# A change to a kernel

A Trainium2 kernel in raw Bass. Each change is traced through the code before it is run; then its result is given, and at the end why.

## The inputs

The reference program's inputs, by name, type and shape:

~~~text
x: float32 [8, 128, 256]
fside_S2_0: float32 [128]
ctx_2048: float32 [8, 128, 256]
L0_attn_W_q: float32 [256, 256]
L0_attn_W_kv: float32 [256, 256]
L0_attn_W_o: float32 [256, 256]
L0_xattn_k: float32 [16, 256]
L0_ffn_W1: float32 [8, 256, 512]
L0_ffn_b1: float32 [8, 512]
L0_ffn_W2: float32 [8, 512, 512]
L0_ffn_b2: float32 [8, 512]
L0_ffn_W3: float32 [8, 512, 256]
L0_ffn_b3: float32 [8, 256]
L0_ffn_Wg: float32 [256, 8]
L0_ffn_bg: float32 [8]
L1_attn_Wqa: float32 [256, 192]
L1_attn_Wqb: float32 [192, 2048]
L1_attn_Wkva: float32 [256, 128]
L1_attn_Wkvb: float32 [64, 3072]
L1_attn_Wo: float32 [2048, 256]
L1_xattn_wq: float32 [256, 256]
L1_xattn_bq: float32 [256]
L1_xattn_wkv: float32 [512, 256]
L1_xattn_bkv: float32 [512]
L1_xattn_wp: float32 [256, 256]
L1_xattn_bp: float32 [256]
L1_ffn_w_gate: float32 [1024, 256]
L1_ffn_w_up: float32 [1024, 256]
L1_ffn_w_down: float32 [256, 1024]
~~~

## The kernel

This version passes the check below. Parts that the changes do not touch are left out, as marked.

~~~python
from contextlib import ExitStack
import numpy as np
import concourse.bass as bass
from concourse import mybir
P = 128
NT = 8
D = 256
DC = D // P
NE = 8
FH = 512
FC = FH // P
CH = 8
# ... lines 13 to 17 left out
QL = 192
# ... lines 19 to 21 left out
ROUND = 12582912.0
# ... lines 23 to 63 left out
    parts["before"] = np.tile(np.tril(np.ones((NE, NE))).reshape(1, -1), (P, 1))
# ... lines 65 to 71 left out
def decoder_kernel(nc, a, out):
    with ExitStack() as ctx:
        named = {}
        def sem(name):
            if name not in named:
                named[name] = ctx.enter_context(nc.semaphore(name))
            return named[name]
# ... lines 79 to 112 left out
        fsd = sb("fsd", [P, 2, 4])
# ... lines 114 to 138 left out
        xn = sb("xn", [P, NT, D], F32, sx)
# ... lines 140 to 207 left out
        eqf = sb("eqf", [P, 4, D], F32)
        eqi = sb("eqi", [P, 4, D], BF16)
# ... lines 210 to 231 left out
        xi = sb("xi", [P, NT, D], BF16, s56)
# ... lines 233 to 242 left out
        q5T, q5r = xnT, xn
# ... lines 244 to 249 left out
        oq = sb("oq", [P, 2, D], F32, s5)
        oi = sb("oi", [P, 2, D], BF16, s5)
# ... lines 252 to 260 left out
        fq = sb("fq", [P, 2, 1024], F32, s6)
        fhi = sb("fhi", [P, 2, 1024], BF16, s6)
# ... lines 263 to 291 left out
        def _(sp):
# ... lines 293 to 378 left out
            with sp.Fori(0, NT) as t:
                sp.wait_ge(sem("x6_added"), t + 3)
# ... lines 381 to 383 left out
        def _(pool):
# ... lines 385 to 426 left out
            for t in range(NT):
                for r in range(2):
                    pool.indirect_dma_start(xs[:, :], bass.IndirectOffsetOnAxis(ap=pos[:, r, t:t + 1], axis=0), xn[:, t, :], None).then_inc(sem("scattered"), 16)
# ... lines 430 to 474 left out
            pool.wait_ge(sem("xi_ready"), 1)
# ... lines 476 to 481 left out
        def _(act):
# ... lines 483 to 682 left out
            def ternary_rounded(k):
                act.wait_ge(sem("w6_scale"), 1)
                nc.scalar.activation(fw[:, k, :], fw[:, k, :], ACT.Copy, bias=ROUND, scale=fws[:, 3, k:k + 1]).then_inc(sem("w6_rounded"), 1)
# ... lines 686 to 732 left out
            for t in range(SCALED_BY_VECTOR, NT):
                nc.scalar.activation(xn[:, t, :], xn[:, t, :], ACT.Copy, bias=ROUND, scale=xsc[:, 2, t:t + 1]).then_inc(sem("xn_scaled"), 1)
# ... lines 735 to 740 left out
            def rounded(i, u):
                act.wait_ge(sem("f_step"), i * 10 + (5 * u + 5))
                nc.scalar.activation(fq[:, u, :], fh[:, u, :], ACT.Copy, bias=ROUND, scale=fsd[:, u, 2:3]).then_inc(sem("fq_ready"), 1)
# ... lines 744 to 758 left out
        def _(dve):
            own = [0]
            def then(ins):
                own[0] += 1
                ins.then_inc(sem("dve_own"), 1)
                dve.wait_ge(sem("dve_own"), own[0])
# ... lines 765 to 779 left out
            def normalise(s, n, lo, hi):
# ... lines 781 to 788 left out
                for t in range(lo, hi):
                    nc.vector.tensor_scalar(xn[:, t, :], x[:, t, :], mv[:, t, 0:1], rs[:, t, 1:2], ALU.subtract, ALU.mult).then_inc(sem("xn_ready"), 1)
# ... lines 791 to 836 left out
            for k in range(4):
                two = slice(2 * k, 2 * k + 2)
                dve.wait_ge(sem("xn_ready"), NT + 2 * k + 2)
                nc.vector.scalar_tensor_tensor(wsk[:, two, :], xn[:, two, :], skip[:, 0:1], cx[:, two, :],
# ... lines 841 to 903 left out
            then(nc.vector.tensor_scalar(tl[:, 0, :], tl[:, 0, :], ROUND, None, ALU.add))
            then(nc.vector.tensor_scalar(tl[:, 0, :], tl[:, 0, :], -ROUND, None, ALU.add))
            then(nc.vector.tensor_tensor(tri[:], cst["before"].rearrange("p (e f) -> p e f", e=NE), tl[:, 0, :].unsqueeze(1).to_broadcast([P, NE, NE]), ALU.mult))
            then(nc.vector.tensor_reduce(tl[:, 1, :], tri[:], AX.X, ALU.add))
            then(nc.vector.tensor_tensor(tl[:, 2, :], tl[:, 1, :], tl[:, 0, :], ALU.subtract))
            then(nc.vector.tensor_scalar(tl[:, 2, :], tl[:, 2, :], float(SLOTS), -1.0, ALU.mult, ALU.add))
            then(nc.vector.tensor_tensor(sel[:], rank, pre[:, 0:NT, :], ALU.add))
            then(nc.vector.tensor_tensor(sel[:], sel[:], tl[:, 2, :].unsqueeze(1).to_broadcast([P, NT, NE]), ALU.add))
            burst(nc.vector.tensor_tensor(pick[:, r], pick[:, r], sel[:], ALU.mult) for r in range(2))
            burst(nc.vector.tensor_reduce(posf[:, r], pick[:, r], AX.X, ALU.add) for r in range(2))
            nc.vector.tensor_copy(pos[:], posf[:]).then_inc(sem("route_ready"), 1)
            then(nc.vector.tensor_tensor(eidg[:], cst["iota"].unsqueeze(2).to_broadcast([P, 16, NE - 1]),
                                         tl[:, 1, 0:NE - 1].unsqueeze(1).to_broadcast([P, 16, NE - 1]), ALU.is_ge))
            then(nc.vector.tensor_reduce(eidf[:], eidg[:], AX.X, ALU.add))
            nc.vector.tensor_copy(eid[:], eidf[:]).then_inc(sem("route_ready"), 1)
            def split_low(k):
                cols = slice(2048 * (k % 2), 2048 * (k % 2) + 2048)
                dve.wait_ge(sem("w_hi"), k - POOL_HALVES + 1)
                nc.vector.tensor_tensor(wsp[:, k // 2, 1, cols], wraw[:, k % 2, :], wsp[:, k // 2, 0, cols], ALU.subtract).then_inc(sem("w_split_dve"), 1)
            for k in range(10, 14):
                split_low(k)
            for k in range(4):
                dve.wait_ge(sem("gate_psum"), k + 6)
                xt = x[:, 2 * k:2 * k + 2, :].rearrange("p t d -> p (t d)")
                nc.vector.tensor_tensor(xt, xt, bank[k][:], ALU.add).then_inc(sem("b3_added"), 1)
            split_low(14)
            split_low(15)
            dve.wait_ge(sem("b3_added"), 4)
            dve.sem_inc(sem("h2_lo"), CREDIT)
            dve.sem_inc(sem("xgT_split"), 1)
            def split_rows(i, u):
                dve.wait_ge(sem("xgT_psum"), i * 2 + (u + 1))
                nc.vector.tensor_copy(xgT[:, u, 0].rearrange("p c n -> p (c n)"), bank[6][:]).then_inc(sem("xgT_hi"), 1)
                dve.wait_ge(sem("xgT_hi"), i * 2 + (u + 1))
                nc.vector.tensor_tensor(xgT[:, u, 1].rearrange("p c n -> p (c n)"), bank[6][:], xgT[:, u, 0].rearrange("p c n -> p (c n)"),
                                        ALU.subtract).then_inc(sem("xgT_split"), 1)
            def split_hidden(layer, i, u):
                h = h1 if layer == 1 else h2
                for p in range(2):
                    n = i * 4 + (2 * u + p)
                    hi = h[:, 0, 2 * p:2 * p + 2, :].rearrange("p f n -> p (f n)")
                    dve.wait_ge(sem(f"h{layer}_f32"), n + (1 + CREDIT))
                    nc.vector.tensor_copy(hi, hf[:, p, :]).then_inc(sem("h_hi"), 1)
                    dve.wait_ge(sem("h_hi"), i * 8 + (4 * u + 2 * layer + p - 1))
                    nc.vector.tensor_tensor(h[:, 1, 2 * p:2 * p + 2, :].rearrange("p f n -> p (f n)"), hf[:, p, :], hi, ALU.subtract).then_inc(sem(f"h{layer}_lo"), 1)
            split_rows(0, 0)
            split_rows(0, 1)
            split_hidden(1, 0, 0)
            with dve.Fori(0, ET // 2 - 1) as i:
                for u in range(2):
                    split_hidden(2, i, u)
                    split_hidden(1, i + u, 1 - u)
                    split_rows(i + 1, u)
            last = ET // 2 - 1
            split_hidden(2, last, 0)
            split_hidden(1, last, 1)
            split_rows(last + 1, 0)
            split_hidden(2, last, 1)
            split_hidden(1, last + 1, 0)
            split_hidden(2, last + 1, 0)
            def add_experts(i):
                for t in range(2 * i, 2 * i + 2):
                    for r in range(2):
                        dve.wait_ge(sem(f"gathered{i}"), 16 * 4)
                        add = nc.vector.scalar_tensor_tensor(x[:, t, :], yg[:, t, r, :], top[:, t, r:r + 1], x[:, t, :], ALU.mult, ALU.add)
                        if r:
                            add.then_inc(sem("x3_added"), 1)
                            stats(4, t)
                        else:
                            then(add)
            def add_tile(i, u):
                dve.wait_ge(sem("out4_psum"), i * 2 + (u + 1))
                xt = x[:, bass.ds(i * 2 + u, 1), :].rearrange("p t d -> p (t d)")
                nc.vector.tensor_tensor(xt, xt, bank[7][:, 0:D], ALU.add).then_inc(sem("x4_added"), 1)
            def project_head(p):
                dve.wait_ge(sem("o_psum"), p + 1)
                heads = bank[1][:].rearrange("p (h d) -> p h d", h=H4)
                then(nc.vector.reciprocal(i5[:, p % 2, :].unsqueeze(2), heads[:, :, 16:17]))
                nc.vector.tensor_tensor(o5[:, p % 2, :].rearrange("p (h d) -> p h d", h=H4), heads[:, :, 0:16],
                                        i5[:, p % 2, :].unsqueeze(2).to_broadcast([P, H4, 16]), ALU.mult).then_inc(sem("o5_read"), 1)
                dve.wait_ge(sem("o5_read"), p + 1)
            def project_rest(p):
                then(nc.vector.tensor_reduce(osc[:, p, 0:1], o5[:, p % 2, :], AX.X, ALU.max, apply_absolute_value=True))
# ... lines 987 to 996 stand in the diff
                sn_ = cst["sin"].rearrange("p (f two) -> p f two", two=2)
                turned = rk[:, 1].rearrange("p (f two) -> p f two", two=2)
                dve.wait_ge(sem("kvn_psum"), i * 2 + (u + 1))
                nc.vector.tensor_copy(kvr[:, u, 0:64], kv[:, 0:64]).then_inc(sem("rk_step"), 1)
                nc.vector.tensor_tensor(rk[:, 0], kv[:, 64:128], cst["cos"], ALU.mult).then_inc(sem("rk_step"), 1)
                for two in range(2):
                    nc.vector.tensor_tensor(turned[:, :, two], pe_[:, :, 1 - two], sn_[:, :, two], ALU.mult).then_inc(sem("rk_step"), 1)
                dve.wait_ge(sem("rk_step"), i * 8 + (4 * u + 4))
                nc.vector.tensor_tensor(kvr[:, u, 64:128], rk[:, 0], rk[:, 1], ALU.add).then_inc(sem("kvr_ready"), 1)
            dve.sem_inc(sem("s4_masked"), 2)
            dve.sem_inc(sem("pT_ready"), 2)
            dve.sem_inc(sem("x4_added"), 1)
            for i in range(NT // 2):
                add_experts(i)
                normalise(4, 4 + i, 2 * i, 2 * i + 2)
                if i >= 2:
                    rope_k(0, i - 2)
            def scales(dst_scale, dst_inverse, largest, floor):
                then(nc.vector.tensor_scalar(dst_scale, largest, 1.0 / 127.0, 1e-8 if floor else EPS, ALU.mult, ALU.max if floor else ALU.add))
                then(nc.vector.reciprocal(dst_inverse, dst_scale))
            def quantise_weights(part):
                ew4 = ew[:].rearrange("p w c n -> p (w c) n")
                if part == 0:
                    dve.wait_ge(sem("w5_loaded"), 112)
                    then(nc.vector.tensor_reduce(esc[:, 0, :], ew4, AX.X, ALU.max, apply_absolute_value=True))
                    scales(esc[:, 1, :], esc[:, 2, :], esc[:, 0, :], True)
                elif part == 1:
                    for k in range(4):
                        if k >= DC:
# ... lines 1026 to 1033 stand in the diff
                u, g = steps[j]
                dve.wait_ge(sem("exp_ready"), i * 8 + (j + 1))
                nc.vector.reciprocal(rinv[:, u, 4 * g:4 * g + 4], rsum[:, u, 4 * g:4 * g + 4]).then_inc(sem("r4_ready"), 1)
            def pair4(i, after):
                for j, (u, g) in enumerate(steps):
                    hs = slice(4 * g, 4 * g + 4)
                    dve.wait_ge(sem("s4_psum"), i * 8 + (j + 1))
                    nc.vector.scalar_tensor_tensor(sm[:, u, hs, :], bank[5 + g % 2][:].rearrange("p (h n) -> p h n", h=4), S4, causal,
                                                   ALU.mult, ALU.add).then_inc(sem("s4_masked"), 1)
                    dve.wait_ge(sem("s4_masked"), i * 8 + (j + 3))
                    nc.vector.tensor_reduce(nm[:, u, hs], sm[:, u, hs, :], AX.X, ALU.max, negate=True).then_inc(sem("nm_ready"), 1)
                    if j >= 2:
                        invert(i, j - 2)
                    if j >= 3:
                        copy_pT(i, j - 3)
                invert(i, 6)
                invert(i, 7)
                for j in range(5, 8):
                    copy_pT(i, j)
                if after is None:
                    for t in range(NT - 2):
                        stats(5, t)
                quantise_weights(i)
                for u in range(2):
                    if after is not None:
                        rope_k(after, u)
                    add_tile(i, u)
            def copy_pT(i, j):
                u, g = steps[j]
                dve.wait_ge(sem("pt4_psum"), i * 8 + (j + 1))
                nc.vector.tensor_copy(pT[:, u, 4 * g:4 * g + 4, :].rearrange("p h n -> p (h n)"), bank[3 + g % 2][:]).then_inc(sem("pT_ready"), 1)
            for i in range(NT // 2):
# ... lines 1066 to 1072 stand in the diff
                dve.sem_inc(sem("xn_scaled" if s == 6 else "scale5_ready"), 1)
                burst(nc.vector.tensor_scalar(xn[:, t, :], xn[:, t, :], xsc[:, 2, t:t + 1], ROUND, ALU.mult, ALU.add)
# ... lines 1075 to 1086 stand in the diff
                dve.wait_ge(sem("prep5_act"), half + 11)
                dve.wait_ge(sem("prep5_psum"), k + 9)
                nc.vector.tensor_tensor(q5r[:, 2 * k:2 * k + 2, :].rearrange("p t s -> p (t s)"), bank[(2, 3, 6, 7)[k]][:],
                                        sx5[:, 4 * half:4 * half + 4, :].rearrange("p t s -> p (t s)"), ALU.mult).then_inc(sem("q5r_ready"), 1)
            dve.wait_ge(sem("prep5_pool"), 3)
            for k in range(4):
                dve.wait_ge(sem("prep5_psum"), k + 13)
                nc.vector.tensor_tensor(vpad[:, 2 * k:2 * k + 2, :, 0:16], bank[(4, 5, 0, 1)[k]][:].rearrange("p (t h d) -> p t h d", t=2, d=16),
                                        bv5[:].rearrange("p (h d) -> p h d", d=16).unsqueeze(1).to_broadcast([P, 2, H4, 16]), ALU.add).then_inc(sem("v5_ready"), 1)
            def most(p):
                for r in range(4):
                    dve.wait_ge(sem("s5_psum"), 4 * p + r + 1)
                    if r == 0 and p >= 2:
                        dve.wait_ge(sem("nT_ready"), p - 1)
                    nc.vector.tensor_reduce(n4[:, p % 2, 32 * r:32 * r + 4], bank[r][:].rearrange("p (h n) -> p h n", h=4), AX.X, ALU.max,
                                            negate=True).then_inc(sem("n5_ready"), 1)
            def add_output5(p):
                dve.wait_ge(sem("out5_psum"), p + 1)
                if p >= 2:
                    dve.wait_ge(sem("x5_added"), p - 1)
                nc.vector.scalar_tensor_tensor(ot[:, p % 2, :], bank[3][:, 0:D], osc[:, p, 1:2], ewb[:], ALU.mult, ALU.mult).then_inc(sem("ot_ready"), 1)
            def ternary(w):
                dve.wait_ge(sem("w6_rounded"), w + 1)
                then(nc.vector.tensor_scalar(fi[:, w, :], fw[:, w, :], -ROUND, 1.0, ALU.add, ALU.min))
                nc.vector.tensor_scalar(fi[:, w, :], fi[:, w, :], -1.0, None, ALU.max).then_inc(sem("w6_ternary"), 1)
            dve.wait_ge(sem("prep5_pool"), 2)
            dve.wait_ge(sem("prep5_act"), 10)
            for p in range(NT + 2):
                if p < NT:
                    most(p)
                if p >= 2:
                    add_output5(p - 2)
                if 1 <= p <= NT:
                    project_head(p - 1)
                    project_rest(p - 1)
                if p == 2:
                    dve.wait_ge(sem("w6_psum"), 1)
                    then(nc.vector.tensor_scalar(fws[:, 2, :], bank[2][:, 0:3], 1.0 / (1024 * D), EPS, ALU.mult, ALU.add))
                    nc.vector.reciprocal(fws[:, 3, :], fws[:, 2, :]).then_inc(sem("w6_scale"), 1)
                if 4 <= p < 7:
                    ternary(p - 4)
# ... lines 1128 to 1134 stand in the diff
            def scales6(i, u):
                nc.vector.tensor_copy(fsn[:, u, :], fsg[:, bass.ds(i * 2 + u, 1), :].rearrange("p t w -> p (t w)")).then_inc(sem("fsn_ready"), 1)
            def gated(i, u):
                def step(n, ins):
                    ins.then_inc(sem("f_step"), 1)
                    dve.wait_ge(sem("f_step"), i * 10 + (5 * u + n))
                dve.wait_ge(sem("fsn_ready"), i * 2 + (u + 1))
                dve.wait_ge(sem("gu_psum"), i * 4 + (2 * u + 2))
                for k in range(2):
                    dve.wait_ge(sem("silu_ready"), i * 4 + (2 * u + k + 1))
                    ins = nc.vector.scalar_tensor_tensor(fh[:, u, 512 * k:512 * k + 512], bank[4 + k][:], fsn[:, u, 1:2], fg[:, u, 512 * k:512 * k + 512],
                                                         ALU.mult, ALU.mult)
                    step(k + 1, ins)
                step(3, nc.vector.tensor_reduce(fsd[:, u, 0:1], fh[:, u, :], AX.X, ALU.max, apply_absolute_value=True))
                step(4, nc.vector.tensor_scalar(fsd[:, u, 1:2], fsd[:, u, 0:1], 1.0 / 127.0, EPS, ALU.mult, ALU.add))
# ... lines 1150 to 1161 stand in the diff
            scales6(0, 0)
            scales6(0, 1)
            gated(0, 0)
            scales6(1, 0)
            gated(0, 1)
            quantised(0, 0)
            with dve.Fori(0, last - 1) as i:
                for u in range(2):
                    scales6(i + 1 + u, 1 - u)
                    gated(i + 1, u)
                    add_down(i, u)
                    quantised(i + u, 1 - u)
            scales6(last, 1)
            gated(last, 0)
            add_down(last - 1, 0)
            quantised(last - 1, 1)
            gated(last, 1)
            add_down(last - 1, 1)
            quantised(last, 0)
            quantised(last, 1)
            add_down(last, 0)
            add_down(last, 1)
        @block.tensor
        def _(pe):
            ident = cst["ident"]
            def transposes(s):
                for half in range(2):
                    for c in range(DC):
                        pe.wait_ge(sem("xn_ready"), NT * (s - 1) + 4 * half + 4)
                        for k in range(4):
                            last = nc.tensor.transpose(bank[2 * half + c][:, P * k:P * k + P], xn[:, 4 * half + k, P * c:P * c + P], ident)
                        last.then_inc(sem("xnT_psum"), 1)
            def all_xnT(s):
                pe.wait_ge(sem("xnT_act"), 2 * s)
                pe.wait_ge(sem("xnT_dve"), 2 * s)
            pe.wait_ge(sem("const_loaded"), 32)
            pe.wait_ge(sem("w1_loaded"), 48)
            for oc in range(DC):
                for dc in range(DC):
                    last = nc.tensor.transpose(bank[4][:, D * oc + P * dc:D * oc + P * dc + P], wo[:, dc, P * oc:P * oc + P], ident)
            last.then_inc(sem("prep1_psum"), 1)
            for ic in range(DC):
                for w, src in enumerate((wq, wkv)):
                    for oc in range(DC):
                        last = nc.tensor.matmul(bank[5 + ic][:, D * w:D * w + D], src[:, oc, P * ic:P * ic + P],
                                                cst["fourier"][:, D * oc:D * oc + D], start=(oc == 0), stop=(oc == DC - 1))
                last.then_inc(sem("prep1_psum"), 1)
            transposes(1)
            all_xnT(1)
            pe.wait_ge(sem("prep1_ready"), 3)
            for t in range(NT):
                if t >= 4:
                    pe.wait_ge(sem("qk_ready"), t - 3)
                for c in range(DC):
                    last = nc.tensor.matmul(bank[t % 4][:], xnT[:, c, t, :], toF[:, c, :], start=(c == 0), stop=(c == DC - 1))
                last.then_inc(sem("qk_psum"), 1)
            pe.wait_ge(sem("prep1_ready"), 1)
            for part in range(3):
                dst = (bank[7][:, 0:D], bank[7][:, D:2 * D], bank[4][:, 0:D])[part]
                for oc in range(DC):
                    last = nc.tensor.matmul(dst, cst["inverse"][:, 384 * oc + P * part:384 * oc + P * part + P], woT[:, oc, :],
                                            start=(oc == 0), stop=(oc == DC - 1))
                if part:
                    last.then_inc(sem("prep1_psum"), 1)
            pe.wait_ge(sem("prep1_ready"), 5)
            def attention_out(t):
                pe.wait_ge(sem("products_ready"), t + 1)
                if t >= 4:
                    pe.wait_ge(sem("x1_added"), t - 3)
                for j in range(4):
                    last = nc.tensor.matmul(bank[t % 4][:, 0:D], pr[:, t % 2, j, :], toO[:, min(j, 2), :], start=(j == 0), stop=(j == 3))
                last.then_inc(sem("attn_psum"), 1)
            for t in range(NT):
                b = bank[4 + t % 4]
                pe.wait_ge(sem("qkn_ready"), 2 * t + 2)
                if t >= 4:
                    pe.wait_ge(sem("kqT_ready"), t - 3)
                for part in range(2):
                    nc.tensor.matmul(b[:, P * part:P * part + P], qk[:, t, D + P * part:D + P * part + P], cst["upper"], start=True, stop=True)
                for part in range(2):
# ... lines 1242 to 1380 left out
            def turn_pair(i):
                pe.wait_ge(sem("xn_ready"), 3 * NT + 2 * i + 2)
                for c in range(DC):
                    for k in range(2):
                        last = nc.tensor.transpose(bank[3 + i][:, 2 * P * c + P * k:2 * P * c + P * k + P], xn[:, 2 * i + k, P * c:P * c + P], ident)
# ... lines 1386 to 1544 left out
            def turn_x(s):
                pe.wait_ge(sem("xi_ready"), s - 4)
                for c in range(DC):
                    b16 = bank[c + (4 if s == 5 else 0)][:].bitcast(BF16)
                    for t in range(NT):
                        last = nc.tensor.transpose(b16[:, P * t:P * t + P], xi[:, t, P * c:P * c + P], identb[:])
# ... lines 1551 to 1556 left out
            pe.wait_ge(sem("eqi_ready"), 1)
            b16 = bank[6][:].bitcast(BF16)
            for w in range(2):
                for ic in range(DC):
                    for oc in range(DC):
                        at = 512 * w + D * ic + P * oc
                        last = nc.tensor.transpose(b16[:, at:at + P], eqi[:, 2 * w + oc, P * ic:P * ic + P], identb[:])
# ... lines 1564 to 1634 left out
            def turn_o5(p):
                pe.wait_ge(sem("oi_ready"), p + 1)
                b16 = bank[5][:, 0:P].bitcast(BF16)
                for c in range(DC):
                    last = nc.tensor.transpose(b16[:, P * c:P * c + P], oi[:, p % 2, P * c:P * c + P], identb[:])
# ... lines 1640 to 1694 left out
            def down(i, u):
                pe.wait_ge(sem("fhi_ready"), i * 2 + (u + 1))
                b16 = bank[6][:].bitcast(BF16)
                for c in range(8):
                    last = nc.tensor.transpose(b16[:, P * c:P * c + P], fhi[:, u, P * c:P * c + P], identb[:])
                last.then_inc(sem("fhT_psum"), 1)
                pe.wait_ge(sem("fhT_ready"), i * 2 + (u + 1))
                pe.wait_ge(sem("x6_added"), i * 2 + (u + 2))
# ... lines 1703 to 1718 left out
def kernel(**inputs):
# ... lines 1720 to 1740 left out
    low = rope[P:QL].transpose(1, 0, 2, 3).reshape(P, 1, 8, 64)
    host["wqb_rope"] = np.ascontiguousarray(np.concatenate([rope[0:P], low], 1).reshape(P, 3 * 8 * 64))
# ... lines 1743 to 1752 left out
~~~

## The check

Each version is built for the chip and then run in the instruction-level simulator with its race detector on. The run must end, and the outputs must be finite and agree with the reference within bounds. A version can fail by a data race, a semaphore race, a deadlock, NaN or inf, wrong values, a read of memory that it has not written, or a refusal by the build. The simulator fills memory that was never written with NaN and refuses most reads of bytes that still belong to an earlier tile. The race detector takes semaphore waits and drains, with what follows from them, as order. Queue order serves between TensorE's matmuls and transposes, except in the row-tile case below; on another engine it does not order a compute instruction's write after an earlier compute instruction's read, whatever the distance. It also counts as data races, when nothing orders them, two engines on one PSUM bank and 32-partition quadrant, reads included; two matmuls from different row tiles of one tiling mode into one bank and quadrant; and two Pool instructions in which different Q7 cores both read or both write the same 16 partitions, the cores being counted from each operand's start partition. A wait on an engine's compute instruction covers its earlier compute instructions. Most reads of SBUF or PSUM bytes last written under another tensor's name are refused, padding included.

## Change 1, to the kernel above

~~~diff
--- before.py
+++ after.py
@@ -987,10 +987,9 @@
                 then(nc.vector.tensor_scalar(osc[:, p, 1:2], osc[:, p, 0:1], 1.0 / 127.0, 1e-8, ALU.mult, ALU.max))
                 then(nc.vector.reciprocal(osc[:, p, 2:3], osc[:, p, 1:2]))
                 then(nc.vector.tensor_scalar(oq[:, p % 2, :], o5[:, p % 2, :], osc[:, p, 2:3], ROUND, ALU.mult, ALU.add))
-                then(nc.vector.tensor_scalar(oq[:, p % 2, :], oq[:, p % 2, :], -ROUND, 127.0, ALU.add, ALU.min))
                 if p >= 2:
                     dve.wait_ge(sem("oiT_psum"), p - 1)
-                nc.vector.tensor_scalar(oi[:, p % 2, :], oq[:, p % 2, :], -127.0, None, ALU.max).then_inc(sem("oi_ready"), 1)
+                nc.vector.tensor_scalar(oi[:, p % 2, :], oq[:, p % 2, :], -ROUND, None, ALU.add).then_inc(sem("oi_ready"), 1)
             def rope_k(i, u):
                 kv = bank[0][:, P:2 * P]
                 pe_ = kv[:, 64:128].rearrange("p (f two) -> p f two", two=2)
@@ -1026,8 +1025,7 @@
                             then(nc.vector.tensor_scalar(ediag[:, k - DC, :], cst["ident"], esc[:, 1, k:k + 1], None, ALU.mult))
                         then(nc.vector.tensor_scalar(eqf[:, k, :], ew4[:, k, :], esc[:, 2, k:k + 1], ROUND, ALU.mult, ALU.add))
                 elif part == 2:
-                    then(nc.vector.tensor_scalar(eqf[:], eqf[:], -ROUND, 127.0, ALU.add, ALU.min))
-                    nc.vector.tensor_scalar(eqi[:], eqf[:], -127.0, None, ALU.max).then_inc(sem("eqi_ready"), 1)
+                    nc.vector.tensor_scalar(eqi[:], eqf[:], -ROUND, None, ALU.add).then_inc(sem("eqi_ready"), 1)
             causal = cst["causal"].unsqueeze(1).to_broadcast([P, 4, P])
             steps = [(u, g) for u in range(2) for g in range(4)]
             def invert(i, j):
@@ -1066,7 +1064,7 @@
                 pair4(i, i + 1 if i + 1 < NT // 2 else None)
             nc.vector.tensor_tensor(bkm[:], bk5[:].unsqueeze(2).to_broadcast([P, DC, 2]), cst["parity"].unsqueeze(1).to_broadcast([P, DC, 2]), ALU.mult).then_inc(sem("bkm_ready"), 1)
             layernorm(5)
-            def quantise_x(s, low):
+            def quantise_x(s):
                 dve.wait_ge(sem("xn_ready"), NT * s)
                 then(nc.vector.tensor_reduce(xsc[:, 0, :], xn[:], AX.X, ALU.max, apply_absolute_value=True))
                 scales(xsc[:, 1, :], xsc[:, 2, :], xsc[:, 0, :], s == 5)
@@ -1075,12 +1073,11 @@
                       for t in range(SCALED_BY_VECTOR if s == 6 else NT))
                 if s == 6:
                     dve.wait_ge(sem("xn_scaled"), 1 + NT - SCALED_BY_VECTOR)
-                then(nc.vector.tensor_scalar(xn[:], xn[:], -ROUND, 127.0, ALU.add, ALU.min))
-                nc.vector.tensor_scalar(xi[:], xn[:], low, None, ALU.max).then_inc(sem("xi_ready"), 1)
+                nc.vector.tensor_scalar(xi[:], xn[:], -ROUND, None, ALU.add).then_inc(sem("xi_ready"), 1)
             def xiT_copy(s):
                 dve.wait_ge(sem("xiT_psum"), 2 * (s - 5) + 2)
                 nc.vector.tensor_copy(xiT[:, 1].rearrange("p t s -> p (t s)"), bank[5 if s == 5 else 1][:].bitcast(BF16)).then_inc(sem("xiT_ready"), 1)
-            quantise_x(5, -127.0)
+            quantise_x(5)
             xiT_copy(5)
             for k in range(4):
                 half, c = k // 2, k % 2
@@ -1128,7 +1125,7 @@
             for t in range(NT - 2):
                 stats(6, t)
             layernorm(6)
-            quantise_x(6, -128.0)
+            quantise_x(6)
             burst(nc.vector.tensor_scalar(fsg[:, :, w], xsc[:, 1, :], fws[:, 2, w:w + 1], None, ALU.mult) for w in range(2))
             xiT_copy(6)
             dve.sem_inc(sem("x6_added"), 2)
@@ -1150,12 +1147,12 @@
                 nc.vector.reciprocal(fsd[:, u, 2:3], fsd[:, u, 1:2]).then_inc(sem("f_step"), 1)
             def quantised(i, u):
                 dve.wait_ge(sem("fq_ready"), i * 2 + (u + 1))
+                dve.wait_ge(sem("x6_added"), i * 2 + (u + 1))
                 nc.vector.tensor_scalar(fsd[:, u, 3:4], fsd[:, u, 1:2], fws[:, 2, 2:3], None, ALU.mult).then_inc(sem("fq_step"), 1)
-                nc.vector.tensor_scalar(fq[:, u, :], fq[:, u, :], -ROUND, 127.0, ALU.add, ALU.min).then_inc(sem("fq_step"), 1)
-                dve.wait_ge(sem("fq_step"), i * 4 + (2 * u + 2))
-                nc.vector.tensor_scalar(fhi[:, u, :], fq[:, u, :], -128.0, None, ALU.max).then_inc(sem("fhi_ready"), 1)
+                nc.vector.tensor_scalar(fhi[:, u, :], fq[:, u, :], -ROUND, None, ALU.add).then_inc(sem("fhi_ready"), 1)
             def add_down(i, u):
                 dve.wait_ge(sem("down_psum"), i * 2 + (u + 1))
+                dve.wait_ge(sem("fq_step"), i * 2 + (u + 1))
                 xt = x[:, bass.ds(i * 2 + u, 1), :].rearrange("p t d -> p (t d)")
                 nc.vector.scalar_tensor_tensor(xt, bank[7][:, 0:D], fsd[:, u, 3:4], xt, ALU.mult, ALU.add).then_inc(sem("x6_added"), 1)
             last = NT // 2 - 1
~~~

### Trace

1. The diff, hunk by hunk.
- Hunk 1, `project_rest`: drops the in-place `then()` on `oq`; `oi` becomes `oq - ROUND`. Touches `oq`, `oi`, `dve_own`, `oi_ready`.
- Hunk 2, `quantise_weights` part 2: drops the in-place `then()` on `eqf`; `eqi` becomes `eqf - ROUND`.
- Hunks 3 to 5, `quantise_x`: loses `low` and the in-place `then()` on `xn`; `xi` becomes `xn - ROUND`; both calls are adjusted.
- Hunk 6, `quantised`: gains a wait `x6_added >= i*2+u+1`, loses the in-place op on `fq` and the `fq_step` wait. `add_down` gains a wait `fq_step >= i*2+u+1`.

2. Values: can a scaled value leave [-127, 127] without the clamps? The largest value comes from `ALU.max, apply_absolute_value=True`, and the scale is `max(largest/127, 1e-8)` or `largest/127 + EPS`. So |value × inverse| is at most 127 times (1 + a few fp32 roundings). Adding `ROUND` = 1.5·2^23 rounds to an integer, and 127.0001 rounds to 127. Subtracting `ROUND` is exact, and integers up to 127 are exact in bf16. For `fq`, `rounded` uses `scale=fsd[:, u, 2:3]`, the inverse built from the same `fh` row. The clamps never acted, so the values are unchanged.

3. Operands: each new op is VectorE `tensor_scalar`, fp32 SBUF in, bf16 SBUF out, one immediate. No PSUM, new name or new space is involved. Each input is written under its own name by the `ROUND` op before it.

4. Hunk 1. `oq` is written by `then(... osc[:, p, 2:3], ROUND ...)`, which waits for itself, so the `oi` op reads finished data. The slot is rewritten at p+2, after the `then()` calls of `project_rest(p+1)`; a wait on a later VectorE instruction covers the `oi` op of p. The `oiT_psum >= p - 1` wait stays. `dve_own` is counted by `own[0]` at build time, so one `then()` fewer leaves it consistent.

5. Hunk 2. Part 1 writes `eqf` through `then()` in `pair4(1)`; part 2 reads it in `pair4(2)`. The removed `then()` also ordered what follows, `rope_k(3, 0)` and `add_tile(2, 0)`. Does either need it? `rope_k(3, 0)` rewrites `rk`, last read by the `kvr_ready` op of `rope_k(2, 1)` in `pair4(1)`. The waits `s4_masked >= i*8 + j + 3` in `pair4(2)` are on later VectorE instructions and cover that read. `add_tile` touches `x` and `bank[7]` behind `out4_psum`. `eqi_ready` still rises once.

6. Hunks 3 to 5, the read of `xn`. For s=5 the `burst` writes all 8 tiles, and the next VectorE op reads `xn[:]`. That next op read `xn[:]` before the change as well, with no wait between, so the order has to come from `burst`, whose body is left out. The read's position relative to `burst` has not moved. For s=6 the wait `xn_scaled >= 1 + NT - SCALED_BY_VECTOR` covers ScalarE's tiles and is kept.

7. Later writers of `xn`. The `xi` op is still the last reader of `xn`, with the same `xi_ready` increment. `q5r` aliases `xn` and is written after `xiT_copy(5)`, which waits `xiT_psum >= 2`. `turn_x` waits on `xi_ready` before its transposes, so the chain orders the `q5r` write after the read. `xn` now keeps the `ROUND` offset; no printed line reads it before `q5r` or `normalise` overwrites it.

8. Hunk 6, VectorE order with n = 2i+u and last = 3: G0, G1, Q0; trip i=0: G2, A0, Q1, G3, A1, Q2; trip i=1: G4, A2, Q3, G5, A3, Q4; tail: G6, A4, Q5, G7, A5, Q6, Q7, A6, A7. G is `gated`, Q `quantised`, A `add_down`. `x6_added` starts at 2 from `dve.sem_inc`, so A(m) brings it to m+3.

9. The new wait in Q(n) is `x6_added >= n+1`, meaning A(n-2) is complete. Q0 needs 1 and Q1 needs 2, both met by the credit. Q2 needs 3 = A0, Q4 needs 5 = A2, Q6 needs 7 = A4, Q7 needs 8 = A5. Each of those A's is issued before its Q, and A(m) depends only on `down(m)`, which waits on Q(m) and `x6_added >= m+2` = A(m-1). No cycle forms. The wait orders the write of `fsd[:, u, 3:4]` after A(n-2) read it.

10. Semaphore question: Q0 waits for 1 while the credit adds 2 at once. Can different increments meet it? The credit is issued on the same queue before the wait, and A0 comes after Q0. Q1 waits for 2 with A0 in flight, but the value was 2 already. The credit comes first and all later increments are on VectorE compute instructions, so each threshold names one event.

11. `fq_step` now rises once per Q. A(n) waits for n+1, which is Q(n)'s `fsd` write. A0 needs 1 (Q0), A1 needs 2 (Q1), A5 needs 6 (Q5), A6 needs 7, A7 needs 8 = the total. That closes the read of `fsd[:, u, 3:4]`. No other waiter on `fq_step` is printed; ScalarE lines 744 to 758 are left out.

12. What else did the removed `fq_step` wait order? It covered Q(n)'s read of `fsd[:, u, 1:2]` against `step(4)` of G(n+2), which rewrites it. In G(n+2), `step(1)` to `step(3)` each wait on a later VectorE instruction, and Q(n) precedes G(n+2) in every case (Q0–G2, Q1–G3, Q5–G7). The read is covered.

13. `fq` slot reuse. ScalarE's `rounded(n+2)` writes `fq[:, u]` after `f_step >= 5(n+2)+5`, the reciprocal of G(n+2), which follows Q(n) on VectorE and covers its read of `fq`. Q(n)'s read waits on `fq_ready >= n+1`.

14. `fhi` slot reuse. Q(n) writes `fhi[:, u]`, read by the transposes of `down(n-2)`. A(n-2) waits `down_psum >= n-1`, and Q(n) now waits for A(n-2) to complete. The `down_psum` increment is left out; the printed part of `down` puts the transposes first. The change only strengthens this order.

15. A(n) after Q(n+0..1) shares no further buffer: `x` and `bank[7]` sit behind `down_psum`. `scales6` writes `fsn[:, u]`, whose last reader in `gated` is followed by `step` waits.

16. Weighing. Values are unchanged (step 2), no deadlock forms (step 9), and the counts match (steps 9, 11). The riskiest new access is A(n)'s read of `fsd[:, u, 3:4]`, closed by `dve.wait_ge(sem("fq_step"), i * 2 + (u + 1))`. The forecast is a pass.

Verdict before the run: it passes the check (chance of passing: 88 in 100).

### Result

The version passed the check. It also gave the right result on a Trainium2 chip.

## Why change 1 passed

A near version failed with a data race:

~~~text
RaceCondition: Single-core race (core 0)
WRITE(fsd) without proper synchronization with prior op READ(fsd) which is DVE instruction #965, but this WRITE is only synchronized with DVE instructions through #964.
Prior Instruction I-3513 : DVE TensorScalarPtr wait:S[fq_step]>=6 out=[dt.float32@x_set+1280:[[2048, 128], [1, 256]]] in=[dt.float32@bank7_set:[[512, 128], [1, 256]], dt.float32@fsd_set+7:[[8, 128], [1, 1]], dt.float32@x_set+1280:[[2048, 128], [1, 256]]] op0=AluOpType.mult reverse0=False op1=AluOpType.add reverse1=False apply_transpose=False is_tensor_scalar_addr=False is_scalar_tensor_tensor=True is_tensor_tensor_scan=False negate_second_output=False  update:S[x6_added]++1
[cut]
~~~

From that version to this one:

~~~diff
--- before.py
+++ after.py
@@ -1148,4 +1148,5 @@
             def quantised(i, u):
                 dve.wait_ge(sem("fq_ready"), i * 2 + (u + 1))
+                dve.wait_ge(sem("x6_added"), i * 2 + (u + 1))
                 nc.vector.tensor_scalar(fsd[:, u, 3:4], fsd[:, u, 1:2], fws[:, 2, 2:3], None, ALU.mult).then_inc(sem("fq_step"), 1)
                 nc.vector.tensor_scalar(fhi[:, u, :], fq[:, u, :], -ROUND, None, ALU.add).then_inc(sem("fhi_ready"), 1)
~~~

The most fragile place was the two-slot scale `fsd[:, u, 3:4]`. `quantised` writes it for n = 2i+u, and `add_down` reads it, both on VectorE. The check does not take VectorE queue order as ordering a write after an earlier read, so the write for n needs a wait that covers the `add_down` of n-2.

In the old kernel, the wait on `fq_step` inside the previous `quantised` covered it in the loop. In the tail, `quantised(last, 0)` stands between `add_down(last - 1, 1)` and `quantised(last, 1)`, so its wait covered that pair too. The change removes that wait.

The near version's message names the read: I-3513 waits `fq_step>=6`, reads `fsd_set+7` (u = 1, column 3) and `x_set+1280` (tile 5). That is `add_down(last - 1, 1)`. The message is cut before the write, but the only printed write of `fsd[:, 1, 3:4]` after that read is in `quantised(last, 1)`. Its `fq_ready >= 8` reaches back only to the reciprocal that ends `gated(last, 1)`, which matches #964 against the read at #965. For earlier n, `gated` of n+1 stands between the `add_down` of n-2 and `quantised` of n, and its `step` waits cover the read. At n = 7 no `gated` stands there.

The added `dve.wait_ge(sem("x6_added"), i * 2 + (u + 1))` needs 8 at n = 7: the credit of 2 plus six adds, the sixth being that read. The rule comes from the check and the message. The near version on a chip: not run.

The trace in hindsight. Step 9 decided it: "Q7 needs 8 = A5" is exactly the pair of the near version's race, and the step names the write of `fsd[:, u, 3:4]` after the read. Step 16 named another risk, the read closed by `fq_step`. Step 12, listing what the removed wait had ordered, missed this pair.

One clause of step 9 is false as written: A(m) does not depend only on `down(m)`, because `add_down` now also waits on `fq_step` for Q(m). Q(m) is issued before A(m), so the step's conclusion that no cycle forms still holds. No other step's statement is false.

Step 6 rested on the left-out body of `burst`, step 7 on the left-out `xiT_psum` increment, step 11 on left-out ScalarE lines, and steps 9 and 14 on the left-out `down_psum` increment. The pass settles these for this version, as it does the unclamped values of step 2.

To carry over. When a change removes a same-engine semaphore wait from a raw Bass pipelined loop with two-slot buffers, list every earlier read that the wait also covered. Recheck each slot's rewrite in the tail, where the order of stages differs from the loop body.
